# A change to a kernel

A Trainium2 kernel in raw Bass. Each change is traced through the code before it is run; then its result is given, and at the end why.

## The inputs

From the reference program:

~~~python
kernel_name = 'mk_hybrid_d1_jaxref_r8_04bc92'
~~~

The reference program's inputs, by name, type and shape:

~~~text
L0_attn_a_x: float32 [4, 1024, 128]
L0_attn_a_W_q: float32 [128, 64]
L0_attn_a_W_k: float32 [128, 64]
L0_attn_a_W_v: float32 [128, 64]
L0_attn_a_W_o: float32 [64, 128]
L0_attn_b_time_decay: float32 [128]
L0_attn_b_time_mix_k: float32 [128]
L0_attn_b_time_mix_v: float32 [128]
L0_attn_b_time_mix_r: float32 [128]
L0_attn_b_Wk: float32 [128, 128]
L0_attn_b_Wv: float32 [128, 128]
L0_attn_b_Wr: float32 [128, 128]
L0_attn_b_Wo: float32 [128, 128]
L0_ffn_router_W: float32 [128, 8]
L0_ffn_router_b: float32 [8]
L0_ffn_W1: float32 [8, 128, 512]
L0_ffn_b1: float32 [8, 512]
L0_ffn_W2: float32 [8, 512, 128]
L0_ffn_b2: float32 [8, 128]
~~~

## The kernel

This version passes the check below. Parts that the changes do not touch are left out, as marked.

~~~python
from contextlib import ExitStack
import concourse.bass as bass
from concourse import mybir
ALU = mybir.AluOpType
ACT = mybir.ActivationFunctionType
F32 = mybir.dt.float32
BF16 = mybir.dt.bfloat16
I32 = mybir.dt.int32
AX_X = mybir.AxisListType.X
P = 128
GT = 4
EPS = 1e-5
ROUND = 16582912.0
NB = 3
ND = 16
NW = 8
RW = 132
RSTD = P
NMR = P + 1
GATE = P + 2
IDC = P + 3
NOWHERE = 65536
NORM_BATCHES = [[0], [1], [2, 3], [4, 5], [6, 7]]
ROUTE_BATCHES = [[0, 1], [2, 3], [4], [5], [6, 7]]
STAGES = [(1, 9), (3, 8), (4, 22)]
CHOOSE_AT, COUNT_AT, TABLE_AT = 3, 6, 6
def after(eng, sem, n):
    if n > 0:
        eng.wait_ge(sem, n)
def batch_of(batches, g):
    return next(b for b, groups in enumerate(batches) if g in groups)
def batch_ending(batches, g):
    return next((b for b, groups in enumerate(batches) if groups[-1] == g), None)
def hybrid_block(nc, x, w_q, w_k, w_v, w_o, time_decay, mix_v, mix_r, rw_v, rw_r, rw_o,
                 router_w, router_b, w1, b1, w2, b2, out):
    B, T, D = x.shape
    H = w_q.shape[1]
    E, _, DF = w1.shape
    assert D == P and 2 * H == P
    TOK = B * T
    NT = TOK // P
    NG = NT // GT
    assert T // P // GT == 2
    assert NORM_BATCHES[-1][-1] == ROUTE_BATCHES[-1][-1] == NG - 1
    C = DF // P
    ST = NT + E - 1
    GW = GT * P
    YC = P + 1 + E
    VC = H + E
    KC = VC + H
    LASTB = len(ROUTE_BATCHES) - 1
    LASTG = NG - 1
    for b, slots in STAGES[:-1]:
        before_it = sum(n for last, n in STAGES if last < b)
        assert (before_it + slots - 1) * P < (ROUTE_BATCHES[b][-1] + 1) * GW - E * (P - 1)
    assert sum(slots for _, slots in STAGES) == ST and STAGES[-1][0] == LASTB
    CAP = TOK + P
    SPARE = E - 1
    SR = E * CAP + SPARE * P
    x_tok = x.rearrange("b t d -> (b t) d")
    out_tok = out.rearrange("b t d -> (b t) d")
    sorted_rows = [nc.dram_tensor(f"sorted{l}", [SR, RW], F32).ap() for l in range(2)]
    x_mid = nc.dram_tensor("x_mid", [TOK, D], F32).ap()
    x_src = [x_tok, x_mid]
    x_new = [x_mid, out_tok]
    with ExitStack() as ctx:
        def sb(name, shape, dt=F32):
            return ctx.enter_context(nc.sbuf_tensor(name, shape, dt))
        def sem(name):
            return ctx.enter_context(nc.semaphore(name))
        def psum(name, shape):
            return ctx.enter_context(nc.psum_tensor(name, shape, F32))
        bank0 = psum("bank0", [P, 512])
        pair1 = psum("pair1", [P, 2, 512])
        bank3 = psum("bank3", [P, 512])
        pair4 = psum("pair4", [P, 2, 512])
        pair6 = psum("pair6", [P, 2, 512])
        bank = [bank0, pair1[:, 0], pair1[:, 1], bank3, pair4[:, 0], pair4[:, 1], pair6[:, 0], pair6[:, 1]]
        mix_pair = [pair1, pair4]
        ident = sb("ident", [P, P])
        center = sb("center", [P, P])
        causal = sb("causal", [P, P])
        before = sb("before", [P, P], BF16)
        ones_bf = sb("ones_bf", [P, P], BF16)
        ones_col = sb("ones_col", [P, 1])
        neg_half = sb("neg_half", [P, 2 * GT])
        unread = sb("unread", [P, 2 * GT])
        rev8 = sb("rev8", [P, E])
        cap8 = sb("cap8", [P, E])
        slot_p = sb("slot_p", [1, ST])
        wraw = sb("wraw", [P, 3 * H + E])
        wc = sb("wc", [P, 3 * H + E])
        wo_lo = sb("wo_lo", [H, D])
        woT = sb("woT", [P, H])
        wox = sb("wox", [P, YC])
        vec = sb("vec", [P, 3])
        mix_c = sb("mix_c", [P, 2])
        edec = sb("edec", [P, 1])
        decay = sb("decay", [P, 1])
        rwv = sb("rwv", [P, P])
        rwr = sb("rwr", [P, P])
        rwo = sb("rwo", [P, P])
        rwoT = sb("rwoT", [P, P])
        wx = sb("wx", [P, 2, P])
        wp = sb("wp", [P, 2, P])
        rtb = sb("rtb", [P, E])
        b1n = sb("b1n", [E * C, P])
        b1T = sb("b1T", [P, E * C])
        b2b = sb("b2b", [P, E, D])
        w2s = sb("w2s", [P, E, C, D])
        rows = sb("rows", [P, NT, RW])
        stats1 = sb("stats1", [P, NT, 6])
        stats2 = sb("stats2", [P, NT, 6])
        mv1 = sb("mv1", [P, NT, 2])
        mv2 = sb("mv2", [P, NT, 2])
        nmean1 = sb("nmean1", [P, NT])
        nmean2 = sb("nmean2", [P, NT])
        veps1 = sb("veps1", [P, NT])
        veps2 = sb("veps2", [P, NT])
        rstd1 = sb("rstd1", [P, NT])
        std1 = sb("std1", [P, NT])
        nmr1 = sb("nmr1", [P, NT])
        xn = [sb(f"xn{p}", [P, GT, D]) for p in range(2)]
        xnT = [sb(f"xnT{p}", [P, GW]) for p in range(2)]
        x2T = [sb(f"x2T{p}", [P, GW]) for p in range(2)]
        ex = sb("ex", [P, GW])
        rl = sb("rl", [P, GW])
        qk = [sb(f"qk{p}", [P, GW]) for p in range(2)]
        vT = [sb(f"vT{p}", [VC, GW]) for p in range(2)]
        kv = [sb(f"kv{p}", [P, GT, KC]) for p in range(2)]
        zT = [sb(f"zT{p}", [H, GW]) for p in range(2)]
        op = [sb(f"op{p}", [P, GW]) for p in range(2)]
        am = sb("am", [P, GT, P])
        state = [sb(f"state{p}", [H, GT, H]) for p in range(2)]
        dmax = sb("dmax", [P, NT])
        rden = sb("rden", [P, NT])
        sc = [sb(f"sc{p}", [P, 1 + GW]) for p in range(2)]
        sg = sb("sg", [P, GT, D])
        tm = sb("tm", [P, GT, D])
        lold = sb("lold", [P, NT, E])
        lnew = sb("lnew", [P, NT, E])
        lsum = sb("lsum", [P, NT, E])
        ls = sb("ls", [P, NT, E])
        lg = sb("lg", [P, NT, E])
        mx = sb("mx", [P, NT])
        ld = sb("ld", [P, NT, E])
        le = sb("le", [P, NT, E])
        sm = sb("sm", [P, NT])
        rv = sb("rv", [P, NT, E])
        top = sb("top", [P, NT])
        oh = sb("oh", [P, NT, E], BF16)
        posb = [sb(f"posb{b}", [P, GT * len(groups) + 1, E]) for b, groups in enumerate(ROUTE_BATCHES)]
        pick = sb("pick", [P, NT, E])
        place = sb("place", [P, NT], I32)
        tot = sb("tot", [1, len(STAGES), E])
        ntile = sb("ntile", [1, len(STAGES), 2, E])
        gone = sb("gone", [1, len(STAGES), E + 1])
        left = sb("left", [1, len(STAGES), E])
        cumt = sb("cumt", [1, len(STAGES), E])
        jump = sb("jump", [1, len(STAGES), 3, E])
        taken = sb("taken", [1, len(STAGES), 3, E])
        past = sb("past", [1, ST, E])
        prod = sb("prod", [1, ST, E])
        skip = sb("skip", [1, ST])
        ends = sb("ends", [1, E], I32)
        etab = sb("etab", [1, ST], I32)
        rtab = sb("rtab", [1, ST], I32)
        pad = sb("pad", [P, RW])
        pad16 = sb("pad16", [16, P // 16, RW])
        xs = [sb(f"xs{b}", [P, RW]) for b in range(ND)]
        xsn = [sb(f"xsn{b}", [P, D]) for b in range(NB)]
        xsT = [sb(f"xsT{b}", [P, P]) for b in range(NB)]
        w1s = [sb(f"w1s{b}", [P, DF]) for b in range(NW)]
        hT = [sb(f"hT{b}", [P, C, P]) for b in range(NB)]
        ys = [sb(f"ys{b}", [P, D]) for b in range(ND)]
        s_const = sem("s_const")
        s_memset = sem("s_memset")
        s_zeroed = sem("s_zeroed")
        s_wattn = sem("s_wattn")
        s_wo = sem("s_wo")
        s_wc_pe = sem("s_wc_pe")
        s_wc_act = sem("s_wc_act")
        s_wmix = sem("s_wmix")
        s_rtb = sem("s_rtb")
        s_b1 = sem("s_b1")
        s_w2 = sem("s_w2")
        s_decay = sem("s_decay")
        s_setup_pe = sem("s_setup_pe")
        s_setup_dve = sem("s_setup_dve")
        s_x_in = [sem(f"s_x_in{g}") for g in range(NG)]
        BOTH = "st1 rs1 xn xT xTe st2 rs2 lead oh pos posb place xnew lgs".split()
        AS = {n: sem(f"a_{n}") for n in BOTH + ("qkp vp rel v phi z zq kvT kv scores am upd state o oe y "
                                                "dmax rden lold lnew").split()}
        BS = {n: sem(f"b_{n}") for n in BOTH + "scan mix sig vm x2T x2Te logits lnew".split()}
        s_le = [sem(f"s_le{l}") for l in range(2)]
        s_gate = [sem(f"s_gate{l}") for l in range(2)]
        s_route = [sem(f"s_route{l}") for l in range(2)]
        s_table = [sem(f"s_table{l}") for l in range(2)]
        s_etab = [sem(f"s_etab{l}") for l in range(2)]
        s_ends = [sem(f"s_ends{l}") for l in range(2)]
        s_gone = [sem(f"s_gone{l}") for l in range(2)]
        s_pad = sem("s_pad")
        s_spare = sem("s_spare")
        s_fill = [sem(f"s_fill{l}") for l in range(2)]
        s_sent = [[sem(f"s_sent{l}{s}") for s in range(len(STAGES))] for l in range(2)]
        s_xs = [sem(f"s_xs{b}") for b in range(ND)]
        s_w1 = [sem(f"s_w1_{b}") for b in range(NW)]
        s_sct = [sem(f"s_sct{b}") for b in range(ND)]
        s_xsn = sem("s_xsn")
        s_xsT = sem("s_xsT")
        s_xsTe = sem("s_xsTe")
        s_hA = sem("s_hA")
        s_hD = sem("s_hD")
        s_rA = sem("s_rA")
        s_rD = sem("s_rD")
        s_pre = sem("s_pre")
        s_ye = sem("s_ye")
        s_ys = sem("s_ys")
        def stage_of_batch(b):
            return next(s for s, (last, _) in enumerate(STAGES) if b <= last)
        def stage_slots(s):
            first = sum(n for _, n in STAGES[:s])
            return range(first, first + STAGES[s][1])
        def stage_of_slot(i):
            return next(s for s in range(len(STAGES)) if i in stage_slots(s))
        def rows_of_stage(s):
            return GT * sum(len(groups) for b, groups in enumerate(ROUTE_BATCHES) if stage_of_batch(b) == s)
        def tiles(g):
            return slice(g * GT, (g + 1) * GT)
        def span(groups):
            return slice(groups[0] * GT, (groups[-1] + 1) * GT)
        def val(t):
            return rows[:, t, 0:D]
        def column(c, t):
            return rows[:, t, c:c + 1].rearrange("p t o -> p (t o)")
        def per_tile(a, n):
            return a.unsqueeze(2).to_broadcast([P, n, E])
        def dmas(l, i, nbuf):
            return 16 * (l * len(range(i % nbuf, ST, nbuf)) + i // nbuf + 1)
        def ring_total(l, b, nbuf):
            return 16 * l * len(range(b, ST, nbuf))
        def in_16(a):
            return a.rearrange("(p r) w -> p r w", p=16)
        def fill_rows(eng, l, e):
            r = eng.value_load(ends[0:1, e:e + 1], min_val=0, max_val=E * CAP - P)
            eng.dma_start(in_16(sorted_rows[l][bass.ds(r, P), :]), pad16[:]).then_inc(s_fill[l], 16)
        block = ctx.enter_context(nc.Block())
        @block.sync
        def _(sp):
            def load_x(l, g):
                src = x_src[l].rearrange("(n p) d -> p n d", p=P)
                sp.dma_start(rows[:, tiles(g), 0:D], src[:, tiles(g), :]).then_inc(s_x_in[g], 16)
            def load_xs(l, i):
                after(sp, s_sct[i % ND], dmas(l, i, ND) - 16)
                r = sp.value_load(rtab[0:1, i:i + 1], min_val=0, max_val=SR - P)
                sp.dma_start(xs[i % ND][:], sorted_rows[l][bass.ds(r, P), :]).then_inc(s_xs[i % ND], 16)
            for l in range(2):
                load_x(l, 0)
                load_x(l, 1)
                if l == 0:
                    sp.dma_start(wo_lo[:], w_o).then_inc(s_wo, 16)
                    sp.wait_ge(s_zeroed, 1)
                    sp.dma_start(wox[H:P, 0:D], w_o).then_inc(s_wo, 16)
                    sp.dma_start(rtb[:], router_b.rearrange("(o e) -> o e", o=1).to_broadcast([P, E])
                                 ).then_inc(s_rtb, 16)
                for g in range(2, NG):
                    load_x(l, g)
                if l == 0:
                    for dst, src in ((rwo, rw_o), (rwr, rw_r), (rwv, rw_v)):
                        sp.dma_start(dst[:], src).then_inc(s_wmix, 16)
                    for i, v in enumerate((time_decay, mix_v, mix_r)):
                        sp.dma_start(vec[:, i:i + 1], v.rearrange("(h o) -> h o", o=1)).then_inc(s_wmix, 16)
                    sp.dma_start(b1n[:], b1.rearrange("e (c f) -> (e c) f", c=C)).then_inc(s_b1, 16)
                    sp.dma_start(b2b[:].rearrange("p e d -> p (e d)"),
                                 b2.rearrange("e d -> (e d)").rearrange("(o n) -> o n", o=1).to_broadcast([P, E * D])
                                 ).then_inc(s_w2, 16)
                    for e in range(E):
                        sp.dma_start(w2s[:, e], w2[e].rearrange("(c f) d -> f c d", c=C)).then_inc(s_w2, 16)
                    sp.wait_ge(s_pad, 1)
                    for spare_of in range(2):
                        for n in range(SPARE):
                            sp.dma_start(in_16(sorted_rows[spare_of][E * CAP + n * P:E * CAP + (n + 1) * P, :]),
                                         pad16[:]).then_inc(s_spare, 16)
                for s in range(len(STAGES)):
                    if s == len(STAGES) - 1:
                        sp.wait_ge(s_ends[l], 1)
                        for e in range(E):
                            fill_rows(sp, l, e)
                        sp.wait_ge(s_spare, 2 * 16 * SPARE)
                        sp.wait_ge(s_fill[l], 16 * E)
                    sp.wait_ge(s_etab[l], 2 * (s + 1))
                    sp.wait_ge(s_sent[l][s], 16 * (rows_of_stage(s) + (l == 0 and s == 0)))
                    for i in stage_slots(s):
                        load_xs(l, i)
                for b in range(ND):
                    sp.wait_ge(s_sct[b], ring_total(l + 1, b, ND))
        @block.gpsimd
        def _(pool):
            nc.gpsimd.memset(neg_half[:], -0.5)
            nc.gpsimd.memset(ident[:], 0.0)
            nc.gpsimd.memset(center[:], -1.0 / P)
            nc.gpsimd.memset(ones_col[:], 1.0).then_inc(s_memset, 1)
            pool.wait_ge(s_memset, 1)
            nc.gpsimd.affine_select(out=ident[:], in_=ident[:], compare_op=ALU.not_equal, fill=1.0, base=0,
                                    pattern=[[-1, P]], channel_multiplier=1)
            nc.gpsimd.affine_select(out=center[:], in_=center[:], compare_op=ALU.not_equal, fill=1.0 - 1.0 / P,
                                    base=0, pattern=[[-1, P]], channel_multiplier=1).then_inc(s_const, 1)
            def late_constants():
                nc.gpsimd.memset(causal[:], 1.0)
                nc.gpsimd.memset(before[:], 1.0)
                nc.gpsimd.memset(ones_bf[:], 1.0)
                nc.gpsimd.memset(pad[:, 0:IDC], 0.0)
                nc.gpsimd.memset(pad[:, IDC:IDC + 1].bitcast(I32), NOWHERE)
                nc.gpsimd.memset(pad16[:, :, 0:IDC], 0.0)
                nc.gpsimd.memset(pad16[:, :, IDC:IDC + 1].bitcast(I32), NOWHERE).then_inc(s_pad, 1)
                pool.wait_ge(s_pad, 1)
                nc.gpsimd.affine_select(out=causal[:], in_=causal[:], compare_op=ALU.is_ge, fill=0.0, base=0,
                                        pattern=[[1, P]], channel_multiplier=-1)
                nc.gpsimd.affine_select(out=before[:], in_=before[:], compare_op=ALU.is_gt, fill=0.0, base=0,
                                        pattern=[[1, P]], channel_multiplier=-1)
                nc.gpsimd.iota(rev8[:], pattern=[[-1, E]], base=E, channel_multiplier=0,
                               allow_small_or_imprecise_dtypes=True)
                nc.gpsimd.iota(cap8[:], pattern=[[CAP, E]], base=0, channel_multiplier=0,
                               allow_small_or_imprecise_dtypes=True)
                for s, (_, slots) in enumerate(STAGES):
                    first = stage_slots(s)[0]
                    nc.gpsimd.iota(slot_p[:, first:first + slots], pattern=[[P, slots]], base=0,
                                   channel_multiplier=0, allow_small_or_imprecise_dtypes=True)
                nc.gpsimd.iota(column(IDC, slice(0, NT)).bitcast(I32), pattern=[[P, NT]], base=0,
                               channel_multiplier=1).then_inc(s_const, 1)
            def scales(S, b):
                groups = NORM_BATCHES[b]
                t = span(groups)
                n = GT * len(groups)
                pool.wait_ge(S["st1"], 2 * (groups[-1] + 1))
                if S is BS:
                    nc.gpsimd.tensor_scalar(nmean1[:, t], mv1[:, t, 0], -1.0, None, ALU.mult)
                nc.gpsimd.tensor_scalar(veps1[:, t], mv1[:, t, 1], EPS, None, ALU.add).then_inc(S["rs1"], 1)
                pool.wait_ge(S["rs1"], 3 * b + 1)
                nc.gpsimd.tensor_tensor(rstd1[:, t], veps1[:, t], neg_half[:, 0:n], ALU.pow).then_inc(S["rs1"], 1)
                pool.wait_ge(S["rs1"], 3 * b + 2)
                if S is AS:
                    nc.gpsimd.tensor_tensor(std1[:, t], veps1[:, t], rstd1[:, t], ALU.mult).then_inc(S["rs1"], 1)
                else:
                    nc.gpsimd.tensor_tensor(nmr1[:, t], nmean1[:, t], rstd1[:, t], ALU.mult).then_inc(S["rs1"], 1)
            def row_scales(S, b):
                groups = ROUTE_BATCHES[b]
                t = span(groups)
                n = GT * len(groups)
                pool.wait_ge(S["st2"], 2 * (groups[-1] + 1))
                nc.gpsimd.tensor_scalar(nmean2[:, t], mv2[:, t, 0], -1.0, None, ALU.mult)
                nc.gpsimd.tensor_scalar(veps2[:, t], mv2[:, t, 1], EPS, None, ALU.add).then_inc(S["rs2"], 1)
                pool.wait_ge(S["rs2"], 3 * b + 1)
                nc.gpsimd.tensor_tensor(column(RSTD, t), veps2[:, t], neg_half[:, 0:n], ALU.pow).then_inc(S["rs2"], 1)
                pool.wait_ge(S["rs2"], 3 * b + 2)
                nc.gpsimd.tensor_tensor(column(NMR, t), nmean2[:, t], column(RSTD, t), ALU.mult
                                        ).then_inc(S["rs2"], 1)
            def z_dot_q(g):
                p = g % 2
                pool.wait_ge(AS["z"], g + 1)
                pool.wait_ge(AS["phi"], g + 1)
                after(pool, AS["y"], g - 1)
                nc.gpsimd.tensor_tensor(op[p][0:H, :], zT[p][:], qk[p][0:H, :], ALU.mult).then_inc(AS["zq"], 1)
            def old_logits(g):
                pool.wait_ge(AS["kv"], g + 1)
                pool.wait_ge(AS["rs1"], 3 * (batch_of(NORM_BATCHES, g) + 1))
                nc.gpsimd.tensor_tensor(lold[:, tiles(g)], kv[g % 2][:, :, H:VC], per_tile(std1[:, tiles(g)], GT),
                                        ALU.mult).then_inc(AS["lold"], 1)
            def send(l, S, g):
                b = batch_of(ROUTE_BATCHES, g)
                pool.wait_ge(S["xnew"], g + 1)
                pool.wait_ge(S["rs2"], 3 * (b + 1))
                pool.wait_ge(s_gate[l], 2 * (b + 1))
                pool.wait_ge(S["place"], b + 1)
                for t in range(g * GT, (g + 1) * GT):
                    pool.indirect_dma_start(sorted_rows[l], bass.IndirectOffsetOnAxis(ap=place[:, t:t + 1], axis=0),
                                            rows[:, t, :], None).then_inc(s_sent[l][stage_of_batch(b)], 16)
            def scatter(l, i):
                b = i % ND
                pool.wait_ge(s_ys, l * ST + i + 1)
                pool.indirect_dma_start(x_new[l], bass.IndirectOffsetOnAxis(ap=xs[b][:, IDC:IDC + 1].bitcast(I32),
                                                                            axis=0),
                                        ys[b][:], None, bounds_check=TOK - 1, oob_is_err=False
                                        ).then_inc(s_sct[b], 16)
            def experts(l):
                for i in range(ST):
                    scatter(l, i)
                    if i == COUNT_AT - 1:
                        for g in ROUTE_BATCHES[LASTB]:
                            send(l, (AS, BS)[l], g)
            def first_indirect():
                pool.indirect_dma_start(x_new[0], bass.IndirectOffsetOnAxis(ap=pad[:, IDC:IDC + 1].bitcast(I32), axis=0),
                                        pad[:, 0:P], None, bounds_check=TOK - 1, oob_is_err=False
                                        ).then_inc(s_sent[0][0], 16)
            scales(AS, 0)
            late_constants()
            for b in range(1, len(NORM_BATCHES) - 1):
                scales(AS, b)
            first_indirect()
            for k in range(NG + 1):
                if k == 2:
                    scales(AS, len(NORM_BATCHES) - 1)
                if (b := batch_ending(ROUTE_BATCHES, k - 3)) is not None:
                    row_scales(AS, b)
                if 0 <= k - 1 < NG:
                    z_dot_q(k - 1)
                if k - 5 >= 0:
                    send(0, AS, k - 5)
                if 0 <= k - 1 < NG:
                    old_logits(k - 1)
            send(0, AS, 4)
            send(0, AS, 5)
            row_scales(AS, LASTB)
            experts(0)
            for b in range(3):
                scales(BS, b)
            for k in range(NG + 1):
                if k in (2, 4):
                    scales(BS, 2 + k // 2)
                if (b := batch_ending(ROUTE_BATCHES, k - 2)) is not None:
                    row_scales(BS, b)
                if k - 4 >= 0:
                    send(1, BS, k - 4)
            send(1, BS, 5)
            row_scales(BS, LASTB)
            experts(1)
        @block.scalar
        def _(act):
            act.dma_start(wraw[:, 0:H], w_q).then_inc(s_wattn, 16)
            act.dma_start(wraw[:, H:2 * H], w_k).then_inc(s_wattn, 16)
            act.dma_start(wraw[:, 2 * H:3 * H], w_v).then_inc(s_wattn, 16)
            act.dma_start(wraw[:, 3 * H:3 * H + E], router_w).then_inc(s_wattn, 16)
            def fetch_table(function):
                act.wait_ge(s_memset, 1)
                nc.scalar.activation(unread[:], neg_half[:], function)
            def norm(S, g):
                p = g % 2
                b = batch_of(NORM_BATCHES, g)
                act.wait_ge(S["rs1"], 3 * b + (2 if S is AS else 3))
                after(act, S["xT"], g - 1)
                for j in range(GT):
                    t = g * GT + j
                    if S is AS:
                        last = nc.scalar.activation(xn[p][:, j], val(t), ACT.Copy, scale=rstd1[:, t:t + 1])
                    else:
                        last = nc.scalar.activation(xn[p][:, j], val(t), ACT.Identity, bias=nmr1[:, t:t + 1],
                                                    scale=rstd1[:, t:t + 1])
                last.then_inc(S["xn"], 1)
            def evac_xT(S, g, read):
                act.wait_ge(S["xT"], g + 1)
                after(act, S[read], g - 1)
                nc.scalar.copy(xnT[g % 2][:], bank[0][:]).then_inc(S["xTe"], 1)
            def lexp(l, S, b):
                t = span(ROUTE_BATCHES[b])
                act.wait_ge(S["lead"], b + 1)
                nc.scalar.activation(le[:, t], ld[:, t], ACT.Exp).then_inc(s_le[l], 1)
            def phi_parts(g):
                act.wait_ge(AS["qkp"], g + 1)
                after(act, AS["phi"], g)
                nc.scalar.activation(ex[:], bank[1][:], ACT.Exp)
                nc.scalar.activation(rl[:], bank[1][:], ACT.Relu).then_inc(AS["rel"], 1)
            def evac_v(g):
                act.wait_ge(AS["vp"], g + 1)
                after(act, AS["kvT"], g - 1)
                nc.scalar.copy(vT[g % 2][:], bank[2][0:VC, :]).then_inc(AS["v"], 1)
            def evac_kv(g):
                act.wait_ge(AS["kvT"], g + 1)
                after(act, AS["o"], g - 1)
                after(act, AS["lold"], g - 1)
                nc.scalar.copy(kv[g % 2][:, :, VC:KC], bank[1][:, 0:GT * H].rearrange("p (j c) -> p j c", j=GT))
                nc.scalar.copy(kv[g % 2][:, :, 0:VC], bank[3][:, 0:GT * VC].rearrange("p (j c) -> p j c", j=GT)
                               ).then_inc(AS["kv"], 1)
            def evac_o(g):
                act.wait_ge(AS["o"], g + 1)
                after(act, AS["y"], g - 1)
                nc.scalar.copy(op[g % 2][H:P, :], bank[5][H:P, :]).then_inc(AS["oe"], 1)
            def output_weights():
                act.wait_ge(s_wc_pe, 2)
                nc.scalar.copy(woT[:], bank[3][:, 0:H]).then_inc(s_wc_act, 1)
                act.wait_ge(s_wc_pe, 3)
                nc.scalar.copy(wox[H:P, D + 1:YC], bank[3][H:P, H:H + E]).then_inc(s_wc_act, 1)
            def load_w1(l, i):
                after(act, s_hD, l * ST + i - NW + 1)
                act.wait_ge(s_etab[l], 2 * (stage_of_slot(i) + 1))
                e = act.value_load(etab[0:1, i:i + 1], min_val=0, max_val=E - 1)
                act.dma_start(w1s[i % NW][:], w1[bass.ds(e, 1)].rearrange("o d f -> (o d) f")
                              ).then_inc(s_w1[i % NW], 16)
            def attn_slot(k):
                if k < NG:
                    phi_parts(k)
                if 0 <= k - 1 < NG:
                    evac_kv(k - 1)
                if k == NG:
                    for i in range(NW // 2):
                        load_w1(0, i)
                if (b := batch_ending(ROUTE_BATCHES, k - 4)) is not None and b < LASTB - 1:
                    lexp(0, AS, b)
                if k + 1 < NG:
                    evac_xT(AS, k + 1, "vp")
                if k + 2 < NG:
                    norm(AS, k + 2)
                if k < NG:
                    evac_v(k)
                if 0 <= k - 1 < NG:
                    evac_o(k - 1)
                if k == NG:
                    lexp(0, AS, LASTB - 1)
            def gates_of_mix(g):
                act.wait_ge(BS["mix"], g + 1)
                after(act, BS["vm"], g)
                src = mix_pair[g % 2][:].rearrange("t b (j w d) -> t b j w d", j=2, w=2)
                for i in range(2):
                    last = nc.scalar.activation(sg[:, 2 * i:2 * i + 2], src[:, i, :, 1], ACT.Sigmoid)
                last.then_inc(BS["sig"], 1)
            def evac_x2T(g):
                act.wait_ge(BS["x2T"], g + 1)
                after(act, BS["logits"], g - 1)
                nc.scalar.copy(x2T[g % 2][:], bank[3][:]).then_inc(BS["x2Te"], 1)
# ... lines 519 to 533 left out
                def evac_xs(i):
                    act.wait_ge(s_xsT, l * ST + i + 1)
                    after(act, s_hD, l * ST + i - NB + 1)
                    nc.scalar.copy(xsT[i % NB][:], bank[i % 2][:, 0:P]).then_inc(s_xsTe, 1)
                def relu(i):
                    e = act.value_load(etab[0:1, i:i + 1], min_val=0, max_val=E - 1)
                    act.wait_ge(s_hA, l * ST + i + 1)
                    after(act, s_ye, l * ST + i - NB + 1)
                    for c in range(C // 2):
                        last = nc.scalar.activation(hT[i % NB][:, c], bank[2 + i % 2][:, c * P:(c + 1) * P], ACT.Relu,
                                                    bias=b1T[:, bass.ds(e * C + c, 1)])
                    last.then_inc(s_rA, 1)
# ... lines 546 to 586 left out
        def _(dve):
            def moments(S, w, g):
                done = S[("st1", "st2")[w - 1]]
                stats = (stats1, stats2)[w - 1]
                mv = (mv1, mv2)[w - 1]
                for t in range(g * GT, (g + 1) * GT):
                    last = nc.vector.bn_stats(stats[:, t], val(t))
                last.then_inc(done, 1)
                dve.wait_ge(done, 2 * g + 1)
                for t in range(g * GT, (g + 1) * GT):
                    last = nc.vector.bn_aggr(mv[:, t], stats[:, t])
                last.then_inc(done, 1)
            def first_moments(l, g):
                dve.wait_ge(s_x_in[g], 16 * (l + 1))
                moments((AS, BS)[l], 1, g)
# ... lines 602 to 606 left out
                def step(ins):
                    done[0] += 1
                    ins.then_inc(s_route[l], 1)
                    dve.wait_ge(s_route[l], done[0])
# ... lines 611 to 633 left out
            def argmax_of(S, b, t, n, rev, step):
                nc.vector.tensor_tensor(ld[:, t], lg[:, t], per_tile(mx[:, t], n), ALU.subtract
                                        ).then_inc(S["lead"], 1)
                dve.wait_ge(S["lead"], b + 1)
                step(nc.vector.scalar_tensor_tensor(out=rv[:, t], in0=ld[:, t], scalar=0.0, in1=rev,
                                                    op0=ALU.is_equal, op1=ALU.mult))
                step(nc.vector.tensor_reduce(top[:, t], rv[:, t], AX_X, ALU.max))
                nc.vector.tensor_tensor(oh[:, t], rev, per_tile(top[:, t], n), ALU.is_equal).then_inc(S["oh"], 1)
# ... lines 642 to 662 left out
            def by_bank(a):
                return a.rearrange("p (b j) -> p b j", b=2)
            def denominators(g):
                t = tiles(g)
                dve.wait_ge(AS["y"], g + 1)
                nc.vector.tensor_scalar(by_bank(dmax[:, t]), outs[:, :, :, D], 1e-6, None, ALU.max
                                        ).then_inc(AS["dmax"], 1)
                dve.wait_ge(AS["dmax"], g + 1)
                nc.vector.reciprocal(rden[:, t], dmax[:, t]).then_inc(AS["rden"], 1)
            def add_attention(g):
                t = tiles(g)
                dve.wait_ge(AS["rden"], g + 1)
                nc.vector.tensor_tensor(lnew[:, t].rearrange("p (b j) e -> p b j e", b=2), outs[:, :, :, D + 1:YC],
                                        by_bank(rden[:, t]).unsqueeze(3).to_broadcast([P, 2, 2, E]), ALU.mult
                                        ).then_inc(AS["lnew"], 1)
                for j in range(GT):
                    v = val(g * GT + j)
                    last = nc.vector.scalar_tensor_tensor(out=v, in0=outs[:, j // 2, j % 2, 0:D],
                                                          scalar=rden[:, g * GT + j:g * GT + j + 1], in1=v,
                                                          op0=ALU.mult, op1=ALU.add)
                last.then_inc(AS["xnew"], 1)
            def mask_scores(g):
                dve.wait_ge(AS["scores"], g + 1)
                after(dve, AS["o"], g)
                nc.vector.tensor_tensor(am[:], bank[4][:].rearrange("p (j t) -> p j t", j=GT),
                                        causal[:].unsqueeze(1).to_broadcast([P, GT, P]), ALU.mult).then_inc(AS["am"], 1)
            def add_state(g):
                n = GT if g % 2 == 0 else GT - 1
                dve.wait_ge(AS["upd"], g + 1)
                upd = bank[5][0:H, 0:H * n].rearrange("v (j k) -> v j k", j=n)
                if g % 2 == 0:
                    nc.vector.tensor_copy(state[0][:], upd).then_inc(AS["state"], 1)
                else:
                    dve.wait_ge(AS["state"], g)
                    nc.vector.tensor_tensor(state[1][:, 0:n], upd, state[0][:, GT - 1:GT].to_broadcast([H, n, H]),
                                            ALU.add).then_inc(AS["state"], 1)
            def phi(g):
                dve.wait_ge(AS["rel"], g + 1)
                after(dve, AS["o"], g - 1)
                after(dve, AS["zq"], g - 1)
                nc.vector.scalar_tensor_tensor(out=qk[g % 2][:], in0=ex[:], scalar=1.0, in1=rl[:],
                                               op0=ALU.min, op1=ALU.add).then_inc(AS["phi"], 1)
            def scan_z(g):
                p = g % 2
                dve.wait_ge(AS["phi"], g + 1)
                after(dve, AS["z"], g)
                nc.vector.tensor_tensor_scan(zT[p][:], ones_col[H:P, 0:1].to_broadcast([H, GW]), qk[p][H:P, :],
                                             0.0 if p == 0 else zT[0][:, GW - 1:GW], ALU.mult, ALU.add
                                             ).then_inc(AS["z"], 1)
# ... lines 712 to 739 left out
            def scan_mix(g):
                p = g % 2
                dve.wait_ge(BS["xTe"], g + 1)
                after(dve, BS["mix"], g - 1)
                after(dve, BS["scan"], g)
                if p == 1:
                    nc.vector.tensor_copy(sc[1][:, 0:1], sc[0][:, GW:GW + 1])
                nc.vector.tensor_tensor_scan(sc[p][:, 1:1 + GW], decay[:, 0:1].to_broadcast([P, GW]), xnT[p][:],
                                             0.0 if p == 0 else sc[0][:, GW:GW + 1], ALU.mult, ALU.add
                                             ).then_inc(BS["scan"], 1)
            def add_mix(g):
                dve.wait_ge(BS["sig"], g + 1)
                after(dve, BS["xnew"], g)
                src = mix_pair[g % 2][:].rearrange("t b (j w d) -> t b j w d", j=2, w=2)
                for i in range(2):
                    last = nc.vector.tensor_tensor(tm[:, 2 * i:2 * i + 2], sg[:, 2 * i:2 * i + 2], src[:, i, :, 0],
                                                   ALU.mult)
                last.then_inc(BS["vm"], 1)
                dve.wait_ge(BS["vm"], g + 1)
                v = rows[:, tiles(g), 0:D]
                nc.vector.tensor_tensor(v, v, tm[:], ALU.add).then_inc(BS["xnew"], 1)
            def mix_slot(k):
# ... lines 762 to 776 left out
            def keep_logits():
                t = span(ROUTE_BATCHES[LASTB])
                dve.wait_ge(BS["logits"], NG)
                nc.vector.tensor_copy(lnew[:, t], bank[6][:, 0:GT * len(ROUTE_BATCHES[LASTB]) * E].rearrange(
                    "p (j e) -> p j e", e=E)).then_inc(BS["lnew"], 1)
# ... lines 782 to 787 left out
                def step(ins):
                    n[0] += 1
                    ins.then_inc(s_table[l], 1)
                    dve.wait_ge(s_table[l], n[0])
                def per_slot(a):
                    return a.unsqueeze(1).to_broadcast([1, count, E])
# ... lines 794 to 847 left out
            def experts(l):
                def norm_rows(i):
                    b = i % ND
                    dve.wait_ge(s_xs[b], dmas(l, i, ND))
                    after(dve, s_xsT, l * ST + i - NB + 1)
                    nc.vector.tensor_scalar(xsn[i % NB][:], xs[b][:, 0:D], xs[b][:, RSTD:RSTD + 1],
                                            xs[b][:, NMR:NMR + 1], ALU.mult, ALU.add).then_inc(s_xsn, 1)
# ... lines 855 to 869 left out
                def add_y(i):
                    b = i % ND
                    dve.wait_ge(s_ye, l * ST + i + 1)
                    dve.wait_ge(s_pre, l * ST + i + 1)
                    after(dve, s_sct[b], dmas(l, i, ND) - 16)
                    nc.vector.scalar_tensor_tensor(out=ys[b][:], in0=bank[6 + i % 2][:, 0:P],
                                                   scalar=xs[b][:, GATE:GATE + 1], in1=xs[b][:, 0:D],
                                                   op0=ALU.mult, op1=ALU.add).then_inc(s_ys, 1)
                S = (AS, BS)[l]
# ... lines 879 to 928 left out
        def _(pe):
            def weights():
                pe.wait_ge(s_const, 1)
                pe.wait_ge(s_wattn, 16 * 4)
                nc.tensor.matmul(bank[1][:, 0:3 * H + E], center[:], wraw[:], start=True, stop=True
                                 ).then_inc(s_wc_pe, 1)
            def output_weights():
                pe.wait_ge(s_wo, 16 * 2)
                nc.tensor.transpose(bank[3][:, 0:H], wo_lo[:], ident[0:H, 0:H]).then_inc(s_wc_pe, 1)
                pe.wait_ge(s_wc_act, 2)
                nc.tensor.matmul(bank[3][H:P, H:H + E], woT[:], wc[:, 3 * H:3 * H + E], start=True, stop=True
                                 ).then_inc(s_wc_pe, 1)
            def transpose_x(S, g):
                pe.wait_ge(S["xn"], g + 1)
                after(pe, S["xTe"], g)
                for j in range(GT):
                    last = nc.tensor.transpose(bank[0][:, j * P:(j + 1) * P], xn[g % 2][:, j], ident[:])
                last.then_inc(S["xT"], 1)
            def count(S, b, to):
                t = span(ROUTE_BATCHES[b])
                n = GT * len(ROUTE_BATCHES[b])
                pe.wait_ge(S["oh"], b + 1)
                after(pe, S["posb"], 2 * b - 1)
                nc.tensor.matmul(to[:, 0:n * E], before[:], oh[:, t].rearrange("p j e -> p (j e)"), start=True,
                                 stop=False, skip_group_check=True)
                for j in range(n):
                    o = oh[:, t.start + j:t.start + j + 1].to_broadcast([P, n - j, E])
                    last = nc.tensor.matmul(to[:, E * (j + 1):E * (n + 1)].rearrange("p (i e) -> p i e", e=E),
                                            ones_bf[:], o, start=False, stop=(j == n - 1), skip_group_check=True)
                last.then_inc(S["pos"], 1)
            def project_qk(g):
                pe.wait_ge(AS["xTe"], g + 1)
                if g == 0:
                    pe.wait_ge(s_wc_act, 1)
                after(pe, AS["rel"], g)
                after(pe, AS["kv"], g - 1)
                nc.tensor.matmul(bank[1][:], wc[:, 0:2 * H], xnT[g % 2][:], start=True, stop=True
                                 ).then_inc(AS["qkp"], 1)
            def project_v(g):
                after(pe, AS["v"], g)
                counted = [b for b, groups in enumerate(ROUTE_BATCHES) if groups[-1] + 4 <= g]
                after(pe, AS["posb"], 2 * len(counted) - 1)
                nc.tensor.matmul(bank[2][0:VC, :], wc[:, 2 * H:3 * H + E], xnT[g % 2][:], start=True, stop=True
                                 ).then_inc(AS["vp"], 1)
            def score(g):
                p = g % 2
                pe.wait_ge(AS["phi"], g + 1)
                pe.wait_ge(AS["v"], g + 1)
                after(pe, AS["am"], g)
                for j in range(GT):
                    t = slice(j * P, (j + 1) * P)
                    last = nc.tensor.matmul(bank[4][:, t], vT[p][0:H, t], qk[p][0:H, t], start=True, stop=True)
                last.then_inc(AS["scores"], 1)
# ... lines 982 to 994 left out
            def updates(g):
                p = g % 2
                n = GT if p == 0 else GT - 1
                pe.wait_ge(AS["kv"], g + 1)
                after(pe, AS["state"], g)
                for j in range(n):
                    last = nc.tensor.matmul(bank[5][0:H, H * j:H * n].rearrange("v (i k) -> v i k", k=H),
                                            kv[p][:, j, 0:H], kv[p][:, j:j + 1, VC:KC].to_broadcast([P, n - j, H]),
                                            start=(j == 0), stop=(j == n - 1))
                last.then_inc(AS["upd"], 1)
            def read_intra(g):
                p = g % 2
                pe.wait_ge(AS["am"], g + 1)
                after(pe, AS["oe"], g)
                for j in range(GT):
                    t = slice(j * P, (j + 1) * P)
                    nc.tensor.matmul(bank[5][H:P, t], kv[p][:, j, VC:KC], am[:, j], start=(j == 0), stop=False,
                                     skip_group_check=True)
            def read_inter(g):
                p = g % 2
                pe.wait_ge(AS["state"], g + 1)
                for j in range(GT):
                    if p == 0 and j == 0:
                        continue
                    t = slice(j * P, (j + 1) * P)
                    before_t = state[p][:, j - 1] if j > 0 else state[0][:, GT - 1]
                    last = nc.tensor.matmul(bank[5][H:P, t], before_t, qk[p][0:H, t], start=False,
                                            stop=(j == GT - 1), skip_group_check=True)
                last.then_inc(AS["o"], 1)
# ... lines 1024 to 1058 left out
            def mix(g):
                p = g % 2
                pe.wait_ge(BS["scan"], g + 1)
                pe.wait_ge(BS["xTe"], g + 1)
                after(pe, BS["vm"], g - 1)
                for j in range(GT):
                    t = slice(j * P, (j + 1) * P)
                    o = mix_pair[p][:, j // 2, 2 * P * (j % 2):2 * P * (j % 2 + 1)]
                    nc.tensor.matmul(o, xnT[p][:, t], wx[:].rearrange("p w d -> p (w d)"), start=True, stop=False)
                    last = nc.tensor.matmul(o, sc[p][:, t], wp[:].rearrange("p w d -> p (w d)"), start=False,
                                            stop=True)
                last.then_inc(BS["mix"], 1)
            def transpose_x2(g):
                pe.wait_ge(BS["xnew"], g + 1)
                after(pe, BS["x2Te"], g)
                for j in range(GT):
                    last = nc.tensor.transpose(bank[3][:, j * P:(j + 1) * P], val(g * GT + j), ident[:])
                last.then_inc(BS["x2T"], 1)
            def logits(g):
                b = batch_of(ROUTE_BATCHES, g)
                first = (g - ROUTE_BATCHES[b][0]) * GT
                pe.wait_ge(BS["x2Te"], g + 1)
                after(pe, BS["lgs"], b)
                for j in range(GT):
                    last = nc.tensor.matmul(bank[6][:, E * (first + j):E * (first + j + 1)],
                                            x2T[g % 2][:, j * P:(j + 1) * P], wc[:, 3 * H:3 * H + E],
                                            start=True, stop=True)
                last.then_inc(BS["logits"], 1)
            def mix_slot(k):
                if k + 1 < NG:
                    transpose_x(BS, k + 1)
                if 0 <= k - 2 < NG:
                    logits(k - 2)
                if k < NG:
                    mix(k)
                if (b := batch_ending(ROUTE_BATCHES, k - 3)) is not None and b < LASTB:
                    count(BS, b, bank[7])
                if 0 <= k - 1 < LASTG:
                    transpose_x2(k - 1)
            def setup_transposes():
                pe.wait_ge(s_wmix, 16 * 6)
                pe.wait_ge(s_b1, 16)
                nc.tensor.transpose(bank[7][:, 0:P], rwo[:], ident[:])
                nc.tensor.transpose(bank[7][:, P:2 * P], rwr[:], ident[:])
                nc.tensor.transpose(bank[7][:, 2 * P:2 * P + E * C], b1n[:], ident[0:E * C, 0:E * C]
                                    ).then_inc(s_setup_pe, 1)
            def setup_product():
                pe.wait_ge(s_setup_dve, 1)
                nc.tensor.matmul(bank[6][:, 0:P], rwv[:], rwoT[:], start=True, stop=True).then_inc(s_setup_pe, 1)
            def experts(l):
                S = (AS, BS)[l]
                def turn(i):
                    pe.wait_ge(s_xsn, l * ST + i + 1)
                    after(pe, s_xsTe, l * ST + i - 1)
                    nc.tensor.transpose(bank[i % 2][:, 0:P], xsn[i % NB][:], ident[:]).then_inc(s_xsT, 1)
                def first(i):
                    pe.wait_ge(s_xsTe, l * ST + i + 1)
                    pe.wait_ge(s_w1[i % NW], dmas(l, i, NW))
                    for half, ready, used in ((0, s_hA, s_rA), (1, s_hD, s_rD)):
                        after(pe, used, l * ST + i - 1)
                        for c in range(C // 2):
                            f = (half * (C // 2) + c) * P
                            mm = nc.tensor.matmul(bank[2 + 2 * half + i % 2][:, c * P:(c + 1) * P],
                                                  w1s[i % NW][:, f:f + P], xsT[i % NB][:], start=True, stop=True)
                        mm.then_inc(ready, 1)
# ... lines 1124 to 1175 left out
_INS = ['L0_attn_a_x', 'L0_attn_a_W_q', 'L0_attn_a_W_k', 'L0_attn_a_W_v', 'L0_attn_a_W_o',
# ... lines 1177 to 1179 left out
def kernel(**inputs):
# ... lines 1181 to 1186 left out
    for name in _INS:
        a = _np.ascontiguousarray(inputs[name])
        arrays[f"in_{name}"] = a
        args.append(nc.dram_tensor(f"in_{name}", a.shape, _mybir.dt.from_np(a.dtype), kind="ExternalInput").ap())
    out = nc.dram_tensor("out", inputs['L0_attn_a_x'].shape, _mybir.dt.float32, kind="ExternalOutput").ap()
# ... lines 1192 to 1195 left out
~~~

## The check

Each version is built for the chip and then run in the instruction-level simulator with its race detector on. The run must end, and the outputs must be finite and agree with the reference within bounds. A version can fail by a data race, a semaphore race, a deadlock, NaN or inf, wrong values, a read of memory that it has not written, or a refusal by the build. The simulator fills memory that was never written with NaN and refuses most reads of bytes that still belong to an earlier tile. The race detector takes semaphore waits and drains, with what follows from them, as order. Queue order serves between TensorE's matmuls and transposes, except in the row-tile case below; on another engine it does not order a compute instruction's write after an earlier compute instruction's read, whatever the distance. It also counts as data races, when nothing orders them, two engines on one PSUM bank and 32-partition quadrant, reads included; two matmuls from different row tiles of one tiling mode into one bank and quadrant; and two Pool instructions in which different Q7 cores both read or both write the same 16 partitions, the cores being counted from each operand's start partition. A wait on an engine's compute instruction covers its earlier compute instructions. Most reads of SBUF or PSUM bytes last written under another tensor's name are refused, padding included.

## Change 1, to the kernel above

~~~diff
--- before.py
+++ after.py
@@ -14,7 +14,7 @@
 NB = 3
 ND = 16
 NW = 8
-RW = 132
+RW = 144
 RSTD = P
 NMR = P + 1
 GATE = P + 2
~~~

### Trace

1. The diff has one hunk: `RW = 132` becomes `RW = 144`. It touches the width of `sorted_rows` in DRAM and of `rows`, `pad`, `pad16` and `xs` in SBUF, together with every operand that takes a full row of these. No semaphore, PSUM bank or slot index uses `RW` on a printed line.

2. Shapes. `RSTD`, `NMR`, `GATE` and `IDC` are `P` to `P + 3`, so 128 to 131, and do not depend on `RW`. At 132 the row was exactly 128 data columns plus four extras. At 144 there are twelve further columns, 132 to 143, which are 48 bytes per row. A row becomes 576 bytes instead of 528.

3. Sizes. `STAGES` sums to 9 + 8 + 22 = 39 slots and `NORM_BATCHES` ends at group 7, so `NG` is 8, `NT` is 32 and `E` is 8. `rows` grows by 32 × 48 = 1536 bytes per partition, `pad` by 48, `pad16` by 8 × 48 = 384 and the sixteen `xs` by 768. The growth is 2736 bytes. `C` is not printed as a number and `w2s`, `w1s` and `hT` scale with it. With `C` at 4 the printed buffers come to roughly 160 KB, well inside the limit; this stays a small side risk.

4. Do shapes still match across each transfer? `in_16(sorted_rows[...])` gives `[16, 8, RW]` and `pad16` is `[16, P // 16, RW]`, both with 144. `load_xs` moves `[128, 144]` into `xs[i % ND][:]`, again `[P, RW]`. `send` moves `rows[:, t, :]`, 144 wide, to rows of `sorted_rows[l]`, 144 wide. The row indices are counted in rows and `SR` is 8 × 4224 + 896 = 34688 either way. Every shape and bound agrees.

5. Does any semaphore count change? `s_sent`, `s_fill`, `s_spare` and `s_xs` each take 16 per DMA, and the number of DMAs depends on tiles, experts and slots. For instance `sp.wait_ge(s_spare, 2 * 16 * SPARE)` asks for 224 and 14 DMAs give 224. The order between transfers is unchanged.

6. Who writes columns 132 to 143 of `pad16`? The printed writers are `nc.gpsimd.memset(pad16[:, :, 0:IDC], 0.0)`, covering 0 to 130, and `memset(pad16[:, :, IDC:IDC + 1].bitcast(I32), NOWHERE)`, covering 131. At 132 wide they filled the buffer. At 144 wide they leave 12 columns of every row untouched. The same holds for `pad`, but its printed readers take only `pad[:, 0:P]` and `pad[:, IDC:IDC + 1]`, so `pad` is harmless.

7. Who reads them in `pad16`? After `sp.wait_ge(s_pad, 1)`, SP issues the spare fills with source `pad16[:]`, which is all 144 columns. The first trip, with `spare_of` 0 and `n` 0, fetches 16 × 8 × 12 values that nothing has written. All 14 spare DMAs repeat this, as do the eight calls of `fill_rows` in each layer. This read does not depend on the schedule.

8. Who writes columns 132 to 143 of `rows`? `load_x` writes `rows[:, tiles(g), 0:D]`, the row scales write `column(RSTD, t)` and `column(NMR, t)`, and the iota writes `column(IDC, ...)`. The gate writer is in a left-out part (`choose`, `placed`); the printed lines name no column above `IDC`. `send` then reads `rows[:, t, :]` for all 32 tiles in each layer, which takes in the unwritten columns.

9. Could the extra values be harmless? The printed consumers of `xs` take `0:D`, `RSTD`, `NMR`, `GATE` and `IDC`, so the extra columns reach no arithmetic and the result would be right on numbers alone. The check, however, counts a read of unwritten memory as a failure in itself, and the memory holds NaN there, so the copy into `sorted_rows` already takes such bytes as a source.

10. Forecast. Shapes, bounds and counts close. What remains is the read by the spare-fill DMAs of `pad16[:, :, 132:144]`, followed by `send` reading the same columns of `rows`. The spare fill needs only `s_pad` and comes early on SP, before any routed row matters, so it is expected to be met first, as a read of memory never written. A report of NaN on the way is the nearest alternative, and a pass would require plain copies of unwritten bytes to be tolerated.

Verdict before the run: it reads memory that it has not written, or goes out of bounds (chance of passing: 14 in 100).

### Result

The version read memory that it had not written, or went out of bounds.

~~~text
RuntimeError: Attempt to read data for sbuf tensor pad16 (id: 109) accessed memory that's partially uninitialized
~~~

## Trying a fix

Steps 6 and 7 found it: the message names `pad16`, whose columns 132 to 143 no memset writes. Step 8 gives the same slip in `rows`, read by `send`. Both need zeros before `s_pad` rises, since SP and Pool wait on it.

~~~diff
--- before.py
+++ after.py
@@ -312,4 +312,6 @@
                 nc.gpsimd.memset(pad[:, 0:IDC], 0.0)
                 nc.gpsimd.memset(pad[:, IDC:IDC + 1].bitcast(I32), NOWHERE)
+                nc.gpsimd.memset(rows[:, :, IDC + 1:RW], 0.0)
+                nc.gpsimd.memset(pad16[:, :, IDC + 1:RW], 0.0)
                 nc.gpsimd.memset(pad16[:, :, 0:IDC], 0.0)
                 nc.gpsimd.memset(pad16[:, :, IDC:IDC + 1].bitcast(I32), NOWHERE).then_inc(s_pad, 1)
~~~

The new memsets precede the one that increments `s_pad`, so SP's wait covers `pad16` and Pool's own wait covers `rows` before any `send`. They touch only columns 132 to 143, disjoint from every printed writer, and add no count or space. What is left is a left-out line that reads or writes whole rows, or a strided write judged to overlap `load_x`; both look unlikely. Chance of passing: 92 in 100.

The patched version passed the check.

The run confirms that the two memsets remove the refused read and that nothing else in this version fails the check; the patched version was not run on a chip. The patch cures the fault that the check reports: the columns are really written and the wider row stays. The `s_pad` increment now stands behind the `rows` memset, which SP's spare fills do not need. The sentence "Both need zeros before `s_pad` rises" is too strong for `rows`, whose zeros need only be ordered before `send` reads them. The `rows` memset was not tested alone.

## Why change 1 failed

The rule that decides the case, that a source must be written before it is read, is the check's. The message names `pad16`, whose printed readers are all plain DMAs. Before the change the two memsets together filled each row of the padding buffer exactly.

On a chip (not run) the printed consumers of `xs` take only columns up to `IDC`, so stray bytes would be carried but not used, as far as printed lines show.

The trace in hindsight. Steps 6 and 7 decided it. One clause of step 10 is too strong: the spare fill does not need only `s_pad`, since on SP it also stands behind `sp.wait_ge(s_zeroed, 1)`; the forecast does not depend on that. The growth of 2736 bytes, the 34688 rows of `SR`, the 224 on `s_spare` and the 14 DMAs recount correctly.

The result settles the doubt at the end of step 10: a plain copy of unwritten bytes is refused. The message of the failing run does not name step 8's read of `rows` by `send`. The patched version writes those columns, so its pass does not show separately that this read would have been refused too. `pad` still has its last columns unwritten, and the pass agrees with step 6 that they do no harm. The SBUF total in step 3 was an estimate with `C` at 4, but the changed version built and ran.

To carry over. When a row width grows past the columns that slice-wise memsets and loads fill, list the writers of the new columns for every buffer that a DMA or any other instruction reads at full width, padding included.
